# A change to a kernel

A Trainium2 kernel in raw Bass. Each change is traced through the code before it is run; then its result is given, and at the end why.

## The inputs

From the reference program:

~~~python
kernel_name = 'mk_adaln_d1_jaxref_r8_4a8789'
_drawn_inputs = setup_inputs
def setup_inputs(seed: int=0):
    np.random.seed(seed)
    _w = jnp.asarray
    def _L0_attn_setup():
        import jax, jax.numpy as jnp
        import numpy as np
        N_HEAD = 16
        key = jax.random.key(seed)
        k1, k2, k3 = jax.random.split(key, 3)
        B, T, C = (4, 256, 256)
        x = jax.random.normal(k1, (B, T, C), dtype=jnp.float32)
        w_attn = jax.random.normal(k2, (C, 3 * C), dtype=jnp.float32) * (1.0 / np.sqrt(C))
        b_attn = jnp.zeros((3 * C,), dtype=jnp.float32)
        w_proj = jax.random.normal(k3, (C, C), dtype=jnp.float32) * (1.0 / np.sqrt(C))
        b_proj = jnp.zeros((C,), dtype=jnp.float32)
        return {'x': x, 'w_attn': w_attn, 'b_attn': b_attn, 'w_proj': w_proj, 'b_proj': b_proj}
    _L0_attn_in = _L0_attn_setup()
    def _L0_ffn_setup():
        import jax, jax.numpy as jnp
        import numpy as np
        GROUP_SIZE = 64
        def ternary_quant(w_fp32, g=GROUP_SIZE):
            w = w_fp32.astype(jnp.bfloat16)
            w_g = w.reshape(-1, g)
            scale = jnp.clip(jnp.mean(jnp.abs(w_g), axis=-1, keepdims=True), 1e-08, None)
            q = jnp.clip(jnp.round(w_g / scale), -1, 1)
            w_hat = (q * scale).reshape(w.shape)
            return w + jax.lax.stop_gradient(w_hat - w)
        def rms_norm(x):
            eps = jnp.finfo(x.dtype).eps.astype(jnp.float32)
            xf = x.astype(jnp.float32)
            inv = jax.lax.rsqrt(jnp.mean(xf * xf, axis=-1, keepdims=True) + eps)
            return (xf * inv).astype(x.dtype)
        key = jax.random.key(seed)
        k1, k2, k3 = jax.random.split(key, 3)
        B, S, D = (2, 256, 256)
        H = 4 * D
        x = jax.random.normal(k1, (B, S, D), dtype=jnp.float32).astype(jnp.bfloat16)
        w_gate_up = jax.random.normal(k2, (2 * H, D), dtype=jnp.float32) * 0.02
        w_proj = jax.random.normal(k3, (D, H), dtype=jnp.float32) * 0.02
        return {'x': x, 'w_gate_up': w_gate_up, 'w_proj': w_proj}
    _L0_ffn_in = _L0_ffn_setup()
    _L0_c = _w((lambda *s: np.random.randn(*s).astype(np.float32) * 0.05)(4, 256))
    _L0_wmod = _w((lambda *s: np.random.randn(*s).astype(np.float32) * 0.05)(256, 6 * 256) * 256 ** (-0.5))
    _d = {'L0_attn_x': _L0_attn_in['x'], 'L0_attn_w_attn': _L0_attn_in['w_attn'], 'L0_attn_b_attn': _L0_attn_in['b_attn'], 'L0_attn_w_proj': _L0_attn_in['w_proj'], 'L0_attn_b_proj': _L0_attn_in['b_proj'], 'L0_ffn_w_gate_up': _L0_ffn_in['w_gate_up'], 'L0_ffn_w_proj': _L0_ffn_in['w_proj'], 'L0_c': _L0_c, 'L0_wmod': _L0_wmod}
    _x0 = _d['L0_attn_x']
    _d['L0_attn_x'] = jax.random.normal(jax.random.fold_in(jax.random.key(seed), 1), (4, 256, 256), dtype=_x0.dtype)
    del _x0
    return _d
def setup_inputs(seed=0):
    import zlib
    import numpy as np
    out = dict(_drawn_inputs(seed))
    spreads = {'L0_attn_b_attn': (0.0, 0.293), 'L0_attn_b_proj': (0.0, 0.303)}
    factors = {}
    for name, (base, spread) in spreads.items():
        noise = np.random.default_rng([zlib.crc32(name.encode()), seed]).standard_normal(out[name].shape)
        drawn = base * np.exp(spread * noise) if base else spread * noise
        out[name] = jnp.asarray(drawn.astype(out[name].dtype))
    for name, factor in factors.items():
        out[name] = (out[name] * factor).astype(out[name].dtype)
    return out
~~~

## The kernel

This version passes the check below. Parts that the changes do not touch are left out, as marked.

~~~python
from contextlib import ExitStack
import concourse.bass as bass
from concourse import mybir
F32 = mybir.dt.float32
F32R = mybir.dt.float32r
BF16 = mybir.dt.bfloat16
U16 = mybir.dt.uint16
ALU = mybir.AluOpType
ACT = mybir.ActivationFunctionType
AX = mybir.AxisListType
P = 128
BANK = 512
H = 16
# ... lines 14 to 19 left out
NU = H // 2
NRING = 3
NX = 2
QCH = 3
def plan(B, HT):
# ... lines 25 to 50 stand in the diff
        steps += [gu[0], ("pv", i, 1)]
        if ok(i + 2):
            steps.append(("v", i + 2))
        steps.append(gu[1])
        if ok(i + 1):
# ... lines 56 to 62 stand in the diff
    steps += [("gu", B - 1, u) for u in range(HT // 2)] + [("down", B - 1), ("ss", B - 1)]
    return [s for s in steps if s]
def number(steps, kinds):
    return {s: n for n, s in enumerate(s for s in steps if s[0] in kinds)}
def adaln_block(nc, x, w_attn, b_attn, w_proj, b_proj, w_gate_up, w_down, c, wmod, out):
    B, T, C = x.shape
    D = C // H
    CT = C // P
    QB = T // P
    HID = w_down.shape[1]
    HT = HID // P
    GT = 2 * HT
    GU = HT // 2
# ... lines 76 to 78 left out
    KX = KS + SHIFT_PARTS
    NQ = GT * C + CT * HID
    QW = NQ // QCH
# ... lines 82 to 89 stand in the diff
            return ctx.enter_context(nc.sbuf_tensor(name, shape, dt))
        def sem(name):
            return ctx.enter_context(nc.semaphore(name))
        xs = sb("xs", [P, B, QB, C])
        c_sb = sb("c_sb", [B, C])
        wat = sb("wat", [P, CT, 3 * C])
        wpr = sb("wpr", [P, CT, C])
        bqk_rows = sb("bqk_rows", [2, C])
        bqk_by_channel = sb("bqk_by_channel", [2, C])
        bqk = sb("bqk", [P, CT, 2])
        bv = sb("bv", [P, C])
        bpr = sb("bpr", [P, C])
        wguT = sb("wguT", [P, CT, 2 * HID], F32R)
        wdnT = sb("wdnT", [P, HT, C], F32R)
# ... lines 104 to 108 left out
        ident = sb("ident", [P, P])
        ident16 = sb("ident16", [P, P], BF16)
        maskq = sb("maskq", [P, 2, P], BF16)
# ... lines 112 to 118 stand in the diff
        gate = sb("gate", [P, B, 2, C])
        bnst = sb("bnst", [P, QB, 6])
        stat = sb("stat", [P, QB, 2])
# ... lines 122 to 125 left out
        qk32 = sb("qk32", [P, 2 * CT, T])
        qkp = sb("qkp", [P, 3, 2 * CT, T], BF16)
# ... lines 128 to 137 left out
        x1 = [sb(f"x1_{i}", [P, QB, C]) for i in range(2)]
# ... lines 139 to 143 left out
        with ExitStack() as start:
# ... lines 145 to 151 left out
            grow = early("grow", [B, 3, 2 * C])
        probs = sb("probs", [P, NU, UW])
        hb = sb("hb", [P, HT, T])
        hsq = sb("hsq", [P, HT, T])
        hp = sb("hp", [P, 2, HT, T], F32R)
        h2p = sb("h2p", [P, 2, CT, T], F32R)
        qst.append(sb("qst1", [KX, H, T], BF16))
# ... lines 159 to 166 stand in the diff
        const_zero, const_ready, vz_zero, ones_ready = (
            sem(n) for n in ("const_zero", "const_ready", "vz_zero", "ones_ready"))
        ring_full, bank_full = sem("ring_full"), sem("bank_full")
        ring_free = [sem(f"ring_free{i}") for i in range(NRING)]
        bank_free = [sem(f"bank_free{i}") for i in range(NX)]
        csil_ready, grow_ready = sem("csil_ready"), sem("grow_ready")
        wb_ready, wmask_ready, wsign_ready, wmag_ready, what_ready, wq_ready = (
# ... lines 174 to 182 stand in the diff
            sem(n) for n in ("silu_ready", "hhi_ready", "hlo_ready", "sq_ready", "rinv_ready",
                             "out_ready", "out_sent"))
        def ring(*step):
            return U[RING[step] % NRING]
        def bank(*step):
            return X[BANKS[step] % NX]
        def frees(*step):
            if step in RING:
                return ring_free[RING[step] % NRING]
            return bank_free[BANKS[step] % NX]
        def filled(eng, *step):
            if step in RING:
                eng.wait_ge(ring_full, RING[step] + 1)
            else:
                eng.wait_ge(bank_full, BANKS[step] + 1)
        def read(eng, *step):
            if step in RING:
                eng.wait_ge(frees(*step), RING[step] // NRING + 1)
            else:
                eng.wait_ge(frees(*step), BANKS[step] // NX + 1)
# ... lines 203 to 223 stand in the diff
                sp.wait_ge(parts_out, 16 * 3 * (b + 1))
# ... lines 225 to 239 stand in the diff
                for i in range(SHIFT_PARTS):
                    sp.dma_start(qst[b % 2][KS + i:KS + i + 1, :, :], mparts[:, i, :]).then_inc(shift_in, 16)
# ... lines 242 to 250 stand in the diff
                    write_parts(i + 2)
                if i >= 2:
                    send_out(i - 2)
# ... lines 254 to 256 left out
                    send_shift(i + 1)
            for b in range(B - 2, B):
                send_out(b)
# ... lines 260 to 266 stand in the diff
            for m in (ident, ident16):
                nc.gpsimd.affine_select(out=m[:, :], in_=m[:, :], compare_op=ALU.not_equal, fill=1.0, base=0,
                                        pattern=[[-1, P]], channel_multiplier=1).then_inc(const_ready, 1)
            nc.gpsimd.affine_select(out=maskq[:, :, :], in_=maskq[:, :, :], compare_op=ALU.is_ge, fill=MASKED, base=0,
# ... lines 271 to 291 stand in the diff
                pool.wait_ge(pool_step, b + 1)
                for q in range(QB):
                    nc.gpsimd.tensor_tensor(xr[:, q, :], xs[:, b, q, :], gbp[:, :], ALU.add).then_inc(xr_ready, 1)
            def scaled(i):
                mask = wmask[:, i * QW:(i + 1) * QW].rearrange("p (g n) -> p g n", n=GROUP)
                pool.wait_ge(wmask_ready, i + 1)
                nc.gpsimd.tensor_tensor(mask, mask, wscale[:, i * QG:(i + 1) * QG].unsqueeze(2).to_broadcast([P, QG, GROUP]),
                                        ALU.mult).then_inc(wmag_ready, 1)
            def hidden_low(b, u):
                n = GU * b + u
                pool.wait_ge(hhi_ready, n + 1)
                nc.gpsimd.tensor_tensor(hp[:, 1, 2 * u:2 * u + 2, :], hb[:, 2 * u:2 * u + 2, :],
                                        hp[:, 0, 2 * u:2 * u + 2, :].bitcast(F32), ALU.subtract).then_inc(hlo_ready, 1)
            def less_weights(i):
                cols = slice(i * QW, (i + 1) * QW)
                pool.wait_ge(what_ready, i + 1)
                nc.gpsimd.tensor_tensor(wmask[:, cols], wmask[:, cols], wb[:, cols], ALU.subtract)\
                    .then_inc(wmin_ready, 1)
            def square_sum(b, u):
                n = GU * b + u
                pool.wait_ge(sq_ready, n + 1)
                if u >= 2:
                    pool.wait_ge(sum_ready, GU * b + u - 1)
                if u >= 1:
                    nc.gpsimd.tensor_tensor(hsq[:, 0:2, :], hsq[:, 0:2, :], hsq[:, 2 * u:2 * u + 2, :],
                                            ALU.add).then_inc(sum_ready, 1)
                if u == GU - 1:
                    pool.wait_ge(sum_ready, GU * b + u)
                    nc.gpsimd.tensor_tensor(hsq[:, 0, :], hsq[:, 0, :], hsq[:, 1, :], ALU.add).then_inc(sum_ready, 1)
# ... lines 321 to 325 left out
            def rsqrt2(b):
                rsqrt(xn2_var, b + 1, rstd, vareps, rstd2_ready)
# ... lines 328 to 334 left out
            pool.wait_ge(rstd_ready, 2)
            pool.wait_ge(vz_zero, 2)
            nc.gpsimd.memset(kst[1][KS:KX, :, :], 1.0).then_inc(ones_ready, 1)
            pool.wait_ge(ones_ready, 2)
# ... lines 339 to 346 stand in the diff
                    rsqrt1(i + 3)
                residual(i)
                if i == 0:
# ... lines 350 to 383 stand in the diff
                nc.scalar.activation(dst.rearrange("p (d h) -> p d h", h=H), src.rearrange("p (h d) -> p d h", d=D),
                                     ACT.Copy).then_inc(done, 1)
            act.wait_ge(bqk_in, 16)
            by_channel(bqk_by_channel[:, :], bqk_rows[:, :], bqk_ordered)
            act.wait_ge(wqk_in, 16)
# ... lines 389 to 398 left out
            def modulated1(b):
                if b == 0:
                    read(act, "modc", 0)
                else:
                    filled(act, "v", b - 1)
                modulated("trA", b, 2, 0, (hT,))
            def modulated2(b):
# ... lines 406 to 408 left out
                modulated("tr2", b, 6, 4, (h2, h2p[:, 0, :, :]))
            def qk(b):
                filled(act, "qk", b)
# ... lines 412 to 428 stand in the diff
                    filled(act, "pv", b - 1, u // (NU // CT))
                nc.scalar.activation(probs[:, u, :], ring("st", b, u)[:, :, :].rearrange("p a n -> p (a n)")[:, 0:UW],
                                     ACT.Exp, scale=SCALE).then_inc(frees("st", b, u), 1)
# ... lines 432 to 448 left out
            def weight_signs(i):
                cols = slice(i * QW, (i + 1) * QW)
                act.wait_ge(wb_ready, i + 1)
                nc.scalar.activation(wsign[:, cols], wb[:, cols], ACT.Sign).then_inc(wsign_ready, 1)
            def weights(n):
# ... lines 454 to 458 left out
                else:
                    dst = wdnT[:, 2 * (n - 8):2 * (n - 8) + 2, :]
                    src = src.rearrange("p (a n) -> p a n", n=C)
                nc.scalar.activation(dst, src, ACT.Copy).then_inc(frees("wT", n), 1)
            modulated1(0)
            qk(0)
            modulated1(1)
# ... lines 466 to 485 stand in the diff
                        weights(2 * u - 1)
# ... lines 487 to 492 stand in the diff
                        silu(i - 1, u)
                        hidden_high(i - 1, u - 1)
                    hidden_high(i - 1, GU - 1)
# ... lines 496 to 505 left out
        def _(dve):
            steps = [0]
            def link(*instructions):
                for ins in instructions:
# ... lines 510 to 519 stand in the diff
                                            ALU.subtract, ALU.mult).then_inc(done, 1)
            def csil_columns():
                filled(dve, "modT")
                nc.vector.tensor_copy(bqk[:, :, :], bank("modT")[:, CT * B:CT * B + 2 * CT].rearrange("p (t s) -> p t s", s=2))
                nc.vector.tensor_copy(csT[:, :, :], bank("modT")[:, 0:CT * B].rearrange("p (t b) -> p t b", b=B))\
                    .then_inc(frees("modT"), 1)
# ... lines 526 to 531 left out
            def gates():
                filled(dve, "grow")
                raw = bank("grow")[0:B, :]
                sgn, mag, res = grow[:, 0, :], grow[:, 1, :], grow[:, 2, :]
                link(nc.vector.tensor_scalar(sgn, raw, 0.0, 2.0, ALU.is_ge, ALU.mult))
                nc.vector.scalar_tensor_tensor(mag, sgn, -1.0, raw, ALU.add, ALU.mult).then_inc(frees("grow"), 1)
                read(dve, "grow")
                link(nc.vector.tensor_scalar_max(mag, mag, 0.25))
                nc.vector.scalar_tensor_tensor(res, sgn, -1.0, mag, ALU.add, ALU.mult).then_inc(grow_ready, 1)
# ... lines 541 to 551 left out
            def threshold(i):
                mag = wmask[:, i * QW:(i + 1) * QW].rearrange("p (g n) -> p g n", n=GROUP)
                thr = wthr[:, i * QG:(i + 1) * QG]
                nc.vector.tensor_tensor(mag, mag, thr.unsqueeze(2).to_broadcast([P, QG, GROUP]),
                                        ALU.is_gt).then_inc(wmask_ready, 1)
            def signed(i):
                w = wmask[:, i * QW:(i + 1) * QW]
                dve.wait_ge(wsign_ready, i + 1)
                dve.wait_ge(wmag_ready, i + 1)
                nc.vector.tensor_tensor(w, w, wsign[:, i * QW:(i + 1) * QW], ALU.mult).then_inc(what_ready, 1)
            def plus_weights(i):
                w = wmask[:, i * QW:(i + 1) * QW]
                dve.wait_ge(wmin_ready, i + 1)
                nc.vector.tensor_tensor(w, w, wb[:, i * QW:(i + 1) * QW], ALU.add).then_inc(wq_ready, 1)
            def layernorm1(b):
                dve.wait_ge(x_in[b], 16)
                if b >= 1:
# ... lines 569 to 579 stand in the diff
                    filled(dve, "pv", b - 2, CT - 1)
                for kb in range(QB):
                    dst = vz[b % 2][:, kb, :, :].rearrange("p (j a) n -> p j (a n)", a=2)
                    src = bank("v", b)[:, kb * C:(kb + 1) * C].rearrange("p (j a n) -> p j a n", a=2, n=D)
                    bias = bv[:, :].rearrange("p (j a n) -> p j a n", a=2, n=D)
                    for a in range(2):
                        last = nc.vector.tensor_tensor(dst[:, :, 48 * a:48 * a + D], src[:, :, a, :], bias[:, :, a, :],
                                                       ALU.add)
# ... lines 588 to 603 stand in the diff
                    filled(dve, "maxT", b - 1)
                r = ring("m", b, u)
                nc.vector.tensor_reduce(nmax[:, 1, 2 * u:2 * u + 2], r[:, 0, :].rearrange("p (h n) -> p h n", n=T),
                                        axis=AX.X, op=ALU.max, negate=True)
                nc.vector.tensor_reduce(nmax[:, 0, 2 * u:2 * u + 2], r[:, 1, 0:2 * P].rearrange("p (h n) -> p h n", n=P),
                                        axis=AX.X, op=ALU.max, negate=True).then_inc(frees("m", b, u), 1)
            def shifts(b):
# ... lines 611 to 615 left out
                dve.wait_ge(shift_ready, b + 1)
                nc.vector.tensor_tensor(mparts[:, 1, :], m, mparts[:, 0, :], ALU.subtract).then_inc(frees("maxT", b), 1)
            def y(b, t):
                filled(dve, "pv", b, t)
                if b >= 1 and t == 0:
                    filled(dve, "wo", b - 1)
                link(nc.vector.reciprocal(rden[:, :], bank("pv", b, t)[:, T:2 * T]))
                nc.vector.tensor_tensor(yT[:, t, :], bank("pv", b, t)[:, 0:T], rden[:, :], ALU.mult)\
# ... lines 624 to 629 stand in the diff
                last.then_inc(frees("wo", b), 1)
# ... lines 631 to 644 stand in the diff
                    dve.wait_ge(sq_ready, GU * (b - 1) + u + 1)
                    dve.wait_ge(hlo_ready, GU * (b - 1) + u + 1)
                nc.vector.tensor_tensor(hb[:, 2 * u:2 * u + 2, :].rearrange("p a n -> p (a n)"), sg[:, u % 2, :],
                                        ring("gu", b, u)[:, 1, :], ALU.mult).then_inc(frees("gu", b, u), 1)
            def mean_square(b):
                filled(dve, "ss", b)
                nc.vector.tensor_scalar(ms[:, :], bank("ss", b)[:, 0:QB], 1.0 / HID, RMS_EPS, ALU.mult, ALU.add)\
                    .then_inc(frees("ss", b), 1)
            def output(b):
                filled(dve, "down", b)
                dve.wait_ge(rinv_ready, b + 1)
                last = [nc.vector.scalar_tensor_tensor(att[:, q, :], bank("down", b)[:, q * C:(q + 1) * C],
                                                       rinv[:, q:q + 1], gate[:, b, 1, :], ALU.mult, ALU.mult)
                        for q in range(QB)][-1]
                last.then_inc(frees("down", b), 1)
                read(dve, "down", b)
                if b >= 1:
                    dve.wait_ge(out_sent, 16 * b)
                nc.vector.tensor_tensor(ob[:, :, :], att[:, :, :], x1[b % 2][:, :, :], ALU.add).then_inc(out_ready, 1)
# ... lines 664 to 673 left out
            for n in range(3):
                part(1, n)
            values(1)
# ... lines 677 to 698 stand in the diff
                        signed(0)
# ... lines 700 to 720 stand in the diff
                    hidden(i - 1, 1)
# ... lines 722 to 748 stand in the diff
                    nc.tensor.transpose(bank("modT")[:, t * B:(t + 1) * B], c_sb[:, t * P:(t + 1) * P], ident[0:B, 0:B])
                for t in range(CT):
                    last = nc.tensor.transpose(bank("modT")[:, CT * B + 2 * t:CT * B + 2 * t + 2], bqk_by_channel[:, t * P:(t + 1) * P],
                                               ident[0:2, 0:2])
                return last
            def mod_columns(n):
# ... lines 755 to 759 left out
                for j in range(2):
                    for t in range(CT):
                        o = bank("modc", n)[:, (CT * j + t) * B:(CT * j + t + 1) * B]
                        for k in range(CT):
                            first = (3 * n + j) * C + t * P
                            last = mm(o, wmod_sb[:, k, first:first + P], csT[:, k, :], start=(k == 0), stop=(k == CT - 1))
                return last
            def gate_rows():
                pe.wait_ge(gates_in, 16)
                for n, j in enumerate((2, 5)):
                    for k in range(CT):
# ... lines 771 to 779 stand in the diff
                    for q in range(QB):
                        last = nc.tensor.transpose(bank(step, b)[:, t * T + q * P:t * T + (q + 1) * P],
                                                   xn[:, q, t * P:(t + 1) * P], ident[:, :])
# ... lines 783 to 793 left out
            def v(b):
                if b == 0:
                    pe.wait_ge(wv_in, 16)
                for q in range(QB):
                    for k in range(CT):
                        last = mm(bank("v", b)[:, q * C:(q + 1) * C], hT[:, k, q * P:(q + 1) * P], wat[:, k, 2 * C:3 * C],
                                  start=(k == 0), stop=(k == CT - 1))
# ... lines 801 to 807 stand in the diff
                mm(r[:, 0, :].rearrange("p (a n) -> p a n", n=T)[:, :, P:T], ident16[:, :], maskq[:, :, :],
                   start=False, stop=True)
                for a in range(2):
# ... lines 811 to 817 left out
                    last = nc.tensor.transpose(bank("maxT", b)[0:H, q * P:(q + 1) * P], nmax[:, q, :], ident[:, :])
# ... lines 819 to 861 left out
            def gate_up(b, u):
# ... lines 863 to 866 left out
                for g in range(2):
                    for i in range(2):
                        col = g * HID + (2 * u + i) * P
                        for n in range(2 * CT):
                            last = mm(ring("gu", b, u)[:, g, i * T:(i + 1) * T], wguT[:, n % CT, col:col + P],
                                      h2p[:, n // CT, n % CT, :], start=(n == 0), stop=(n == 2 * CT - 1))
                return last
            def down(b):
# ... lines 875 to 892 stand in the diff
                    if n < 8:
                        g, t = divmod(n, CT)
                        src = (4 * g + i) * C + t * P
                        pe.wait_ge(wq_ready, 1 if g < 2 else 2)
                    else:
                        src = GT * C + (i % 2) * HID + (2 * (n - 8) + i // 2) * P
                        pe.wait_ge(wq_ready, QCH)
# ... lines 900 to 906 stand in the diff
            for step in STEPS:
                if step in RING:
                    if RING[step] >= NRING:
                        pe.wait_ge(ring_free[RING[step] % NRING], RING[step] // NRING)
                    run[step[0]](*step[1:]).then_inc(ring_full, 1)
# ... lines 912 to 917 left out
def kernel(**inputs):
# ... lines 919 to 924 left out
    for name in INS:
        a = np.ascontiguousarray(inputs[name])
        arrays[f"in_{name}"] = a
        args.append(nc.dram_tensor(f"in_{name}", a.shape, mb.dt.from_np(a.dtype), kind="ExternalInput").ap())
    shape = arrays["in_L0_attn_x"].shape
    args.append(nc.dram_tensor("out_x", shape, mb.dt.float32, kind="ExternalOutput").ap())
# ... lines 931 to 933 left out
~~~

## The check

Each version is built for the chip and then run in the instruction-level simulator with its race detector on. The run must end, and the outputs must be finite and agree with the reference within bounds. A version can fail by a data race, a semaphore race, a deadlock, NaN or inf, wrong values, a read of memory that it has not written, or a refusal by the build. The simulator fills memory that was never written with NaN and refuses most reads of bytes that still belong to an earlier tile. The race detector takes semaphore waits and drains, with what follows from them, as order. Queue order serves between TensorE's matmuls and transposes, except in the row-tile case below; on another engine it does not order a compute instruction's write after an earlier compute instruction's read, whatever the distance. It also counts as data races, when nothing orders them, two engines on one PSUM bank and 32-partition quadrant, reads included; two matmuls from different row tiles of one tiling mode into one bank and quadrant; and two Pool instructions in which different Q7 cores both read or both write the same 16 partitions, the cores being counted from each operand's start partition. A wait on an engine's compute instruction covers its earlier compute instructions. Most reads of SBUF or PSUM bytes last written under another tensor's name are refused, padding included.

## Change 1, to the kernel above

~~~diff
--- before.py
+++ after.py
@@ -25,26 +25,21 @@
     ok = lambda b: 0 <= b < B
     steps = [("modT",), ("trA", 0), ("modc", 0), ("qk", 0), ("v", 0), ("trA", 1), ("qk", 1), ("grow",), ("modc", 1),
              ("v", 1)]
-    for u in range(NU):
-        steps.append(("m", 0, u))
-        if u < B:
-            steps.append(("gate", u))
-    steps += [("maxT", 0), ("trA", 2), ("qk", 2)]
+    steps += [("m", 0, u) for u in range(NU)] + [("maxT", 0), ("trA", 2), ("qk", 2)]
     for i in range(B):
-        if i >= 1 and ok(i + 2):
-            steps.append(("trA", i + 2))
+        last = i == B - 1
         for u in range(NU):
             steps.append(("st", i, u))
             if ok(i + 1):
                 steps.append(("m", i + 1, u))
             if u == 0 and i >= 1 and ok(i + 2):
                 steps.append(("qk", i + 2))
-            if u == 1 and ok(i - 1):
-                steps.append(("tr2", i - 1))
             if u == 2 and ok(i - 2):
                 steps += [("down", i - 2), ("ss", i - 2)]
-            if u == 5:
+            if u == 5 - last:
                 steps.append(("pv", i, 0))
+            if u == 1 + 3 * last and ok(i - 1):
+                steps.append(("tr2", i - 1))
             if u in (3, 4) and i == 1:
                 steps += [("wT", 2 * u - 2), ("wT", 2 * u - 1)]
         gu = [("gu", i - 1, u) for u in range(HT // 2)] if i >= 1 else [None] * 4
@@ -56,7 +51,10 @@
             steps.append(("maxT", i + 1))
         if i == 0:
             steps += [("wT", n) for n in range(4)]
-        steps += [("wo", i), gu[2], gu[3]]
+        steps.append(("wo", i))
+        if ok(i + 3):
+            steps.append(("trA", i + 3))
+        steps += [gu[2], gu[3]]
         if i == 1:
             steps += [("wT", n) for n in range(8, 12)]
     steps += [("down", B - 2), ("ss", B - 2), ("tr2", B - 1)]
@@ -82,8 +80,9 @@
     QG = QW // GROUP
     STEPS = plan(B, HT)
     RING = number(STEPS, ("qk", "st", "m", "gu"))
-    BANKS = number(STEPS, ("modT", "modc", "grow", "gate", "trA", "v", "pv", "wo", "down", "ss", "tr2", "maxT", "wT"))
+    BANKS = number(STEPS, ("modT", "modc", "grow", "trA", "v", "pv", "wo", "down", "ss", "tr2", "maxT", "wT"))
     scratch = nc.dram_tensor("qk_parts", (2, 3, 2, C, T), BF16, kind="Internal").ap()
+    gate_scratch = nc.dram_tensor("gates", (B, 2 * C), F32, kind="Internal").ap()
     ctx = ExitStack()
     with ctx:
         def sb(name, shape, dt=F32):
@@ -112,7 +111,6 @@
         maskk = sb("maskk", [P, 2, P], BF16)
         onesz = sb("onesz", [P, 2, 32])
         onescol = sb("onescol", [P, 1])
-        pick = sb("pick", [B, B, P])
         expo = sb("expo", [P, QB])
         csT = sb("csT", [P, CT, B])
         modc = sb("modc", [P, 8, B])
@@ -159,8 +157,9 @@
         U = [ctx.enter_context(nc.psum_tensor(f"U{i}", [P, 2, BANK], F32)) for i in range(NRING)]
         X = [ctx.enter_context(nc.psum_tensor(f"X{i}", [P, BANK], F32)) for i in range(NX)]
         x_in = [sem(f"x_in{b}") for b in range(B)]
-        c_in, wmod_in, bqk_in, wqk_in, wv_in, wpr_in, bias_in = (
-            sem(n) for n in ("c_in", "wmod_in", "bqk_in", "wqk_in", "wv_in", "wpr_in", "bias_in"))
+        c_in, wmod_in, bqk_in, wqk_in, wv_in, wpr_in, bv_in, bpr_in, gates_out, gate_in = (
+            sem(n) for n in ("c_in", "wmod_in", "bqk_in", "wqk_in", "wv_in", "wpr_in", "bv_in", "bpr_in",
+                             "gates_out", "gate_in"))
         bqk_ordered, wqk_ordered = sem("bqk_ordered"), sem("wqk_ordered")
         gates_in = sem("gates_in")
         wraw_in = [sem(f"wraw_in{i}") for i in range(QCH)]
@@ -174,9 +173,10 @@
             sem(n) for n in ("wb_ready", "wmask_ready", "wsign_ready", "wmag_ready", "what_ready", "wq_ready"))
         dve_step, pool_step = sem("dve_step"), sem("pool_step")
         var_ready, rstd_ready, xn_ready = sem("var_ready"), sem("rstd_ready"), sem("xn_ready")
+        stack_in = [sem(f"stack_in{i}") for i in range(2)]
         qkhi_ready, wmin_ready, sum_ready = sem("qkhi_ready"), sem("wmin_ready"), sem("sum_ready")
-        part_ready, parts_out, stack_in, shift_ready, shift_in = (
-            sem(n) for n in ("part_ready", "parts_out", "stack_in", "shift_ready", "shift_in"))
+        part_ready, parts_out, shift_ready, shift_in = (
+            sem(n) for n in ("part_ready", "parts_out", "shift_ready", "shift_in"))
         xn2_var, rstd2_ready, xr_ready, x1_ready, xn2_ready, h2lo_ready = (
             sem(n) for n in ("xn2_var", "rstd2_ready", "xr_ready", "x1_ready", "xn2_ready", "h2lo_ready"))
         silu_ready, hhi_ready, hlo_ready, sq_ready, rinv_ready, out_ready, out_sent = (
@@ -203,21 +203,30 @@
         block = ctx.enter_context(nc.Block())
         @block.sync
         def _(sp):
-            sp.dma_start(xs[:, 0, :, :], x[0].rearrange("(q p) c -> p q c", p=P)).then_inc(x_in[0], 16)
+            def load_x(b):
+                sp.dma_start(xs[:, b, :, :], x[b].rearrange("(q p) c -> p q c", p=P)).then_inc(x_in[b], 16)
+            def load_ternary(i):
+                src = (w_gate_up[i * QW // C * P:(i + 1) * QW // C * P, :] if i < QCH - 1 else w_down)
+                sp.dma_start(wraw[:, i * QW:(i + 1) * QW].rearrange("p (t n) -> p t n", n=C if i < QCH - 1 else HID),
+                             src.rearrange("(t p) n -> p t n", p=P)).then_inc(wraw_in[i], 16)
             wa = w_attn.rearrange("(t p) n -> p t n", p=P)
+            load_x(0)
             sp.dma_start(wqk_raw[:, :, :], wa[:, :, 0:2 * C]).then_inc(wqk_in, 16)
-            sp.dma_start(xs[:, 1, :, :], x[1].rearrange("(q p) c -> p q c", p=P)).then_inc(x_in[1], 16)
+            load_x(1)
             sp.dma_start(wat[:, :, 2 * C:3 * C], wa[:, :, 2 * C:3 * C]).then_inc(wv_in, 16)
-            for b in range(2, B):
-                sp.dma_start(xs[:, b, :, :], x[b].rearrange("(q p) c -> p q c", p=P)).then_inc(x_in[b], 16)
+            sp.dma_start(bv[:, :], b_attn[2 * C:3 * C].unsqueeze(0).to_broadcast([P, C])).then_inc(bv_in, 16)
+            load_x(2)
+            sp.dma_start(wmod_sb[:, :, 2 * C:6 * C],
+                         wmod.rearrange("(t p) n -> p t n", p=P)[:, :, 2 * C:6 * C]).then_inc(gates_in, 16)
+            load_ternary(0)
             def write_parts(b):
                 if b >= 2:
-                    sp.wait_ge(stack_in, 16 * 6 * (b - 1))
+                    sp.wait_ge(stack_in[b % 2], 16 * 6 * (b // 2))
                 for i in range(3):
                     if i == 0:
-                        sp.wait_ge(qkhi_ready, b + 1)
+                        sp.wait_ge(qkhi_ready, 2 * CT * (b + 1))
                     else:
-                        sp.wait_ge(part_ready, 3 * b + 1 + i)
+                        sp.wait_ge(part_ready, 6 * b + 4 + i)
                     sp.dma_start(scratch[b % 2, i].rearrange("s (t p) n -> p (s t) n", p=P),
                                  qkp[:, i, :, :]).then_inc(parts_out, 16)
             def read_parts(b):
@@ -225,15 +234,15 @@
                 if b >= 2:
                     filled(sp, "st", b - 2, NU - 1)
                 if b == 1:
-                    filled(sp, "gate", B - 1)
+                    filled(sp, "modc", 1)
                 row = 0
                 for n, top in ((3, 0), (2, 1), (1, 2)):
                     rows = slice(row, row + n * D)
                     sp.dma_start(qst[b % 2][rows, :, :],
-                                 scratch[b % 2, 0:n, 0].rearrange("i (d h) n -> i d (h n)", h=H)).then_inc(stack_in, 16)
+                                 scratch[b % 2, 0:n, 0].rearrange("i (d h) n -> i d (h n)", h=H)).then_inc(stack_in[b % 2], 16)
                     sp.dma_start(kst[b % 2][rows, :, :],
                                  scratch[b % 2, top:top + 1, 1].rearrange("i (d h) n -> i d (h n)", h=H)
-                                 .to_broadcast([n, D, H * T])).then_inc(stack_in, 16)
+                                 .to_broadcast([n, D, H * T])).then_inc(stack_in[b % 2], 16)
                     row += n * D
             def send_shift(b):
                 read(sp, "maxT", b)
@@ -242,9 +251,20 @@
             def send_out(b):
                 sp.wait_ge(out_ready, b + 1)
                 sp.dma_start(out[b].rearrange("(q p) c -> p q c", p=P), ob[:, :, :]).then_inc(out_sent, 16)
-            for b in range(2):
-                write_parts(b)
-                read_parts(b)
+            write_parts(0)
+            read_parts(0)
+            for i in range(1, QCH):
+                load_ternary(i)
+            load_x(3)
+            sp.wait_ge(grow_ready, 1)
+            sp.dma_start(gate_scratch[:, :], grow[:, 2, :]).then_inc(gates_out, 16)
+            write_parts(1)
+            sp.wait_ge(gates_out, 16)
+            sp.dma_start(gate[:, :, :, :].rearrange("p b a n -> p (b a n)"),
+                         gate_scratch.rearrange("b n -> (b n)").unsqueeze(0).to_broadcast([P, 2 * B * C])).then_inc(gate_in, 16)
+            read_parts(1)
+            sp.dma_start(bpr[:, :], b_proj.unsqueeze(0).to_broadcast([P, C])).then_inc(bpr_in, 16)
+            sp.dma_start(wpr[:, :, :], w_proj.rearrange("(t p) n -> p t n", p=P)).then_inc(wpr_in, 16)
             send_shift(0)
             for i in range(B):
                 if i + 2 < B:
@@ -260,7 +280,7 @@
             sp.wait_ge(out_sent, 16 * B)
         @block.gpsimd
         def _(pool):
-            zeros = (ident, ident16, maskq, maskk, onesz, pick)
+            zeros = (ident, ident16, maskq, maskk, onesz)
             for m in zeros:
                 nc.gpsimd.memset(m[:], 0.0).then_inc(const_zero, 1)
             pool.wait_ge(const_zero, len(zeros))
@@ -271,21 +291,18 @@
                                     pattern=[[0, 2], [-1, P]], channel_multiplier=1).then_inc(const_ready, 1)
             nc.gpsimd.affine_select(out=maskk[:, :, :], in_=maskk[:, :, :], compare_op=ALU.is_ge, fill=MASKED, base=0,
                                     pattern=[[0, 2], [1, P]], channel_multiplier=-1).then_inc(const_ready, 1)
-            nc.gpsimd.affine_select(out=pick[:, :, :], in_=pick[:, :, :], compare_op=ALU.not_equal, fill=1.0, base=0,
-                                    pattern=[[-1, B], [0, P]], channel_multiplier=1).then_inc(const_ready, 1)
             for a in range(2):
                 nc.gpsimd.memset(onesz[:, a, D * a:D * a + D], 1.0).then_inc(const_ready, 1)
             nc.gpsimd.memset(onescol[:, :], 1.0).then_inc(const_ready, 1)
             nc.gpsimd.memset(expo[:, :], -0.5).then_inc(const_ready, 1)
-            pool.wait_ge(const_ready, 9)
+            pool.wait_ge(const_ready, 8)
             def rsqrt(ready, count, out_, in_, done):
                 pool.wait_ge(ready, count)
                 nc.gpsimd.tensor_tensor(out_[:, :], in_[:, :], expo[:, :], ALU.pow).then_inc(done, 1)
             def residual(b):
                 if b == 0:
-                    pool.wait_ge(bias_in, 32)
-                    read(pool, "gate", B - 1)
-                    read(pool, "gate", B - 2)
+                    pool.wait_ge(bpr_in, 16)
+                    pool.wait_ge(gate_in, 16)
                 if b >= 1:
                     pool.wait_ge(x1_ready, b)
                 nc.gpsimd.tensor_tensor(gbp[:, :], gate[:, b, 0, :], bpr[:, :], ALU.mult).then_inc(pool_step, 1)
@@ -339,8 +356,9 @@
             rsqrt1(2)
             scaled(0)
             for i in range(B):
-                if i >= 1:
-                    rsqrt2(i - 1)
+                if i == 1:
+                    scaled(2)
+                    less_weights(1)
                 if i >= 2:
                     inverse_rms(i - 2)
                 if i + 3 < B:
@@ -350,34 +368,26 @@
                     less_weights(0)
                     scaled(1)
                 if i == 1:
-                    less_weights(1)
-                    scaled(2)
                     less_weights(2)
                 if i >= 1:
-                    for u in range(GU):
+                    for u in range(GU // 2):
                         hidden_low(i - 1, u)
                         square_sum(i - 1, u)
-            rsqrt2(B - 1)
+                rsqrt2(i)
+                if i >= 1:
+                    for u in range(GU // 2, GU):
+                        hidden_low(i - 1, u)
+                        square_sum(i - 1, u)
             inverse_rms(B - 2)
-            for u in range(GU):
-                hidden_low(B - 1, u)
+            for u in range(GU - 1):
                 square_sum(B - 1, u)
             inverse_rms(B - 1)
         @block.scalar
         def _(act):
             act.dma_start(c_sb[:, :], c).then_inc(c_in, 16)
             act.dma_start(bqk_rows[:, :], b_attn[0:2 * C].rearrange("(s n) -> s n", s=2)).then_inc(bqk_in, 16)
-            wm = wmod.rearrange("(t p) n -> p t n", p=P)
-            act.dma_start(wmod_sb[:, :, 0:2 * C], wm[:, :, 0:2 * C]).then_inc(wmod_in, 16)
-            act.dma_start(wmod_sb[:, :, 2 * C:6 * C], wm[:, :, 2 * C:6 * C]).then_inc(gates_in, 16)
-            act.dma_start(bv[:, :], b_attn[2 * C:3 * C].unsqueeze(0).to_broadcast([P, C])).then_inc(bias_in, 16)
-            act.dma_start(bpr[:, :], b_proj.unsqueeze(0).to_broadcast([P, C])).then_inc(bias_in, 16)
-            for i in range(QCH):
-                src = (w_gate_up[i * QW // C * P:(i + 1) * QW // C * P, :].rearrange("(t p) n -> p t n", p=P)
-                       if i < QCH - 1 else w_down.rearrange("(t p) n -> p t n", p=P))
-                act.dma_start(wraw[:, i * QW:(i + 1) * QW].rearrange("p (t n) -> p t n", n=C if i < QCH - 1 else HID),
-                              src).then_inc(wraw_in[i], 16)
-            act.dma_start(wpr[:, :, :], w_proj.rearrange("(t p) n -> p t n", p=P)).then_inc(wpr_in, 16)
+            act.dma_start(wmod_sb[:, :, 0:2 * C],
+                          wmod.rearrange("(t p) n -> p t n", p=P)[:, :, 0:2 * C]).then_inc(wmod_in, 16)
             act.wait_ge(c_in, 16)
             nc.scalar.activation(c_sb[:, :], c_sb[:, :], ACT.Silu).then_inc(csil_ready, 1)
             def by_channel(dst, src, done):
@@ -412,17 +422,11 @@
                 if b == 0:
                     read(act, "modT")
                 if b >= 1:
-                    act.wait_ge(part_ready, 3 * b)
+                    act.wait_ge(part_ready, 6 * b)
                     act.wait_ge(parts_out, 16 * 3 * b)
-                for o, done in ((qkp[:, 0, :, :], qkhi_ready), (qk32, frees("qk", b))):
-                    for t in range(2 * CT):
-                        last = nc.scalar.activation(o[:, t, :], ring("qk", b)[:, t // CT, (t % CT) * T:(t % CT + 1) * T],
-                                                    ACT.Identity, bias=bqk[:, t % CT, t // CT:t // CT + 1])
-                    last.then_inc(done, 1)
-            def gates(b):
-                filled(act, "gate", b)
-                nc.scalar.activation(gate[:, b, :, :].rearrange("p a n -> p (a n)"), bank("gate", b)[:, :],
-                                     ACT.Copy).then_inc(frees("gate", b), 1)
+                for t in range(2 * CT):
+                    nc.scalar.activation(qkp[:, 0, t, :], ring("qk", b)[:, t // CT, (t % CT) * T:(t % CT + 1) * T],
+                                         ACT.Identity, bias=bqk[:, t % CT, t // CT:t // CT + 1]).then_inc(qkhi_ready, 1)
             def probabilities(b, u):
                 filled(act, "st", b, u)
                 if b >= 1:
@@ -466,20 +470,17 @@
             qk(1)
             for i in range(QCH):
                 cast_weights(i)
-            for b in range(B):
-                gates(b)
-            for i in range(QCH):
-                weight_signs(i)
+            weight_signs(0)
             modulated1(2)
             qk(2)
+            for i in range(1, QCH):
+                weight_signs(i)
             for i in range(B):
-                if i >= 1 and i + 2 < B:
-                    modulated1(i + 2)
                 for u in range(NU):
                     probabilities(i, u)
                     if u == 0 and i >= 1 and i + 2 < B:
                         qk(i + 2)
-                    if u == 1 and i >= 1:
+                    if u == 1 + 3 * (i == B - 1) and i >= 1:
                         modulated2(i - 1)
                     if u in (3, 4) and i == 1:
                         weights(2 * u - 2)
@@ -487,6 +488,8 @@
                 if i == 0:
                     for n in range(4):
                         weights(n)
+                if i + 3 < B:
+                    modulated1(i + 3)
                 if i >= 1:
                     silu(i - 1, 0)
                     for u in range(1, GU):
@@ -510,10 +513,11 @@
                     ins.then_inc(dve_step, 1)
                 steps[0] += len(instructions)
                 dve.wait_ge(dve_step, steps[0])
-            def layernorm(src, ready, n, rsq, done):
+            def moments(src, ready):
                 link(*[nc.vector.bn_stats(bnst[:, q, :], src[:, q, :]) for q in range(QB)])
                 link(*[nc.vector.bn_aggr(stat[:, q, :], bnst[:, q, :]) for q in range(QB)])
                 nc.vector.tensor_scalar_add(vareps[:, :], stat[:, :, 1], LN_EPS).then_inc(ready, 1)
+            def normalized(src, n, rsq, done):
                 dve.wait_ge(rsq, n)
                 for q in range(QB):
                     nc.vector.tensor_scalar(xn[:, q, :], src[:, q, :], stat[:, q, 0:1], rstd[:, q:q + 1],
@@ -569,11 +573,12 @@
                     filled(dve, "trA", b - 1)
                 if b >= 4:
                     filled(dve, "tr2", b - 4)
-                layernorm(xs[:, b, :, :], var_ready, b + 1, rstd_ready, xn_ready)
+                moments(xs[:, b, :, :], var_ready)
+                normalized(xs[:, b, :, :], b + 1, rstd_ready, xn_ready)
             def values(b):
                 filled(dve, "v", b)
                 if b == 0:
-                    dve.wait_ge(bias_in, 32)
+                    dve.wait_ge(bv_in, 16)
                 if b <= 1:
                     dve.wait_ge(vz_zero, 2)
                 else:
@@ -588,16 +593,21 @@
                 last.then_inc(frees("v", b), 1)
             def part(b, n):
                 if n == 0:
+                    filled(dve, "qk", b)
+                    for t in range(2 * CT):
+                        dve.wait_ge(qkhi_ready, 2 * CT * b + CT * (t // CT + 1))
+                        ins = nc.vector.scalar_tensor_tensor(
+                            qk32[:, t, :], ring("qk", b)[:, t // CT, (t % CT) * T:(t % CT + 1) * T],
+                            bqk[:, t % CT, t // CT:t // CT + 1], qkp[:, 0, t, :], ALU.add, ALU.subtract)
+                        ins.then_inc(part_ready if t < 2 * CT - 1 else frees("qk", b), 1)
+                elif n == 1:
                     read(dve, "qk", b)
-                    dve.wait_ge(qkhi_ready, b + 1)
-                    ins = nc.vector.tensor_tensor(qk32[:, :, :], qk32[:, :, :], qkp[:, 0, :, :], ALU.subtract)
-                elif n == 1:
-                    dve.wait_ge(part_ready, 3 * b + 1)
-                    ins = nc.vector.tensor_copy(qkp[:, 1, :, :], qk32[:, :, :])
+                    dve.wait_ge(part_ready, 6 * b + 3)
+                    nc.vector.tensor_copy(qkp[:, 1, :, :], qk32[:, :, :]).then_inc(part_ready, 2)
                 else:
-                    dve.wait_ge(part_ready, 3 * b + 2)
-                    ins = nc.vector.tensor_tensor(qkp[:, 2, :, :], qk32[:, :, :], qkp[:, 1, :, :], ALU.subtract)
-                ins.then_inc(part_ready, 1)
+                    dve.wait_ge(part_ready, 6 * b + 5)
+                    nc.vector.tensor_tensor(qkp[:, 2, :, :], qk32[:, :, :], qkp[:, 1, :, :], ALU.subtract)\
+                        .then_inc(part_ready, 1)
             def maxima(b, u):
                 filled(dve, "m", b, u)
                 if b >= 1 and u == 0:
@@ -624,6 +634,7 @@
                     .then_inc(frees("pv", b, t), 1)
                 read(dve, "pv", b, t)
             def add_attention(b):
+                dve.wait_ge(gate_in, 16)
                 filled(dve, "wo", b)
                 last = [nc.vector.tensor_tensor(att[:, q, :], bank("wo", b)[:, q * C:(q + 1) * C], gate[:, b, 0, :],
                                                 ALU.mult) for q in range(QB)][-1]
@@ -631,14 +642,20 @@
                 read(dve, "wo", b)
                 dve.wait_ge(xr_ready, QB * (b + 1))
                 nc.vector.tensor_tensor(x1[b % 2][:, :, :], att[:, :, :], xr[:, :, :], ALU.add).then_inc(x1_ready, 1)
-            def layernorm2(b):
+            def moments2(b):
                 dve.wait_ge(x1_ready, b + 1)
+                moments(x1[b % 2], xn2_var)
+            def normalized2(b):
                 filled(dve, "trA", min(b + 3, B - 1))
-                layernorm(x1[b % 2], xn2_var, b + 1, rstd2_ready, xn2_ready)
+                normalized(x1[b % 2], b + 1, rstd2_ready, xn2_ready)
             def h2_low(b):
                 read(dve, "tr2", b)
                 nc.vector.tensor_tensor(h2p[:, 1, :, :], h2[:, :, :], h2p[:, 0, :, :].bitcast(F32), ALU.subtract)\
                     .then_inc(h2lo_ready, 1)
+            def hidden_low(b, u):
+                dve.wait_ge(hhi_ready, GU * b + u + 1)
+                nc.vector.tensor_tensor(hp[:, 1, 2 * u:2 * u + 2, :], hb[:, 2 * u:2 * u + 2, :],
+                                        hp[:, 0, 2 * u:2 * u + 2, :].bitcast(F32), ALU.subtract).then_inc(hlo_ready, 1)
             def hidden(b, u):
                 dve.wait_ge(silu_ready, GU * b + u + 1)
                 if b >= 1:
@@ -677,22 +694,25 @@
             for u in range(NU):
                 maxima(0, u)
             shifts(0)
+            part(2, 0)
             magnitudes(0)
             threshold(0)
             for i in range(B):
                 a, m, f, d = i + 2 < B, i + 1 < B, i >= 1, i >= 2
-                if f:
-                    layernorm2(i - 1)
                 for u in range(NU):
                     if m:
                         maxima(i + 1, u)
-                    if a and u >= 1 and u <= 3:
+                    if a and u == 1 and i >= 1:
+                        part(i + 2, 0)
+                    if a and u in (2, 3):
                         part(i + 2, u - 1)
-                    if f and u == 3:
-                        h2_low(i - 1)
-                    if d and u == 3:
+                    if u == 4 and d:
                         mean_square(i - 2)
-                        output(i - 2)
+                    if u == 5:
+                        if d:
+                            output(i - 2)
+                        if f and m:
+                            h2_low(i - 1)
                     if u == 4 and i + 3 < B:
                         layernorm1(i + 3)
                     if i == 0 and u == 4:
@@ -700,21 +720,20 @@
                     if i == 0 and u == 6:
                         magnitudes(1)
                     if i == 1 and u == 0:
-                        signed(1)
-                    if i == 1 and u == 2:
                         plus_weights(1)
+                        signed(2)
                     if u == 6:
                         y(i, 0)
-                if i == 1:
-                    signed(2)
+                if f and not m:
+                    h2_low(i - 1)
                 if i == 0:
                     plus_weights(0)
-                if f:
-                    hidden(i - 1, 0) if i != 1 else None
-                y(i, 1)
+                    threshold(1)
                 if i == 1:
                     plus_weights(2)
-                    hidden(0, 0)
+                if f:
+                    hidden(i - 1, 0)
+                y(i, 1)
                 if a:
                     values(i + 2)
                 if f:
@@ -722,27 +741,32 @@
                 if m:
                     shifts(i + 1)
                 if i == 0:
-                    threshold(1)
                     magnitudes(2)
                 add_attention(i)
+                moments2(i)
+                if i == 0:
+                    threshold(2)
+                    signed(1)
                 if f:
                     hidden(i - 1, 2)
+                normalized2(i)
+                if f:
                     hidden(i - 1, 3)
-                if i == 0:
-                    threshold(2)
-            layernorm2(B - 1)
             mean_square(B - 2)
             output(B - 2)
             h2_low(B - 1)
             for u in range(GU):
                 hidden(B - 1, u)
+                if u >= 1:
+                    hidden_low(B - 1, u - 1)
+            hidden_low(B - 1, GU - 1)
             mean_square(B - 1)
             output(B - 1)
         @block.tensor
         def _(pe):
             mm = nc.tensor.matmul
             def mod_transposed():
-                pe.wait_ge(const_ready, 9)
+                pe.wait_ge(const_ready, 8)
                 pe.wait_ge(csil_ready, 1)
                 pe.wait_ge(bqk_ordered, 1)
                 for t in range(CT):
@@ -771,9 +795,6 @@
                         last = mm(bank("grow")[0:B, n * C:(n + 1) * C], csT[:, k, :], wmod_sb[:, k, j * C:(j + 1) * C],
                                   start=(k == 0), stop=(k == CT - 1))
                 return last
-            def gate_all(b):
-                pe.wait_ge(grow_ready, 1)
-                return mm(bank("gate", b)[:, :], pick[:, b, :], grow[:, 2, :], start=True, stop=True)
             def transposed(step, b):
                 pe.wait_ge(xn_ready if step == "trA" else xn2_ready, QB * (b + 1))
                 for t in range(CT):
@@ -801,7 +822,7 @@
                 return last
             def scores(b, u):
                 q_, k_, r = qst[b % 2], kst[b % 2], ring("m", b, u)
-                pe.wait_ge(stack_in, 16 * 6 * (b + 1))
+                pe.wait_ge(stack_in[b % 2], 16 * 6 * (b // 2 + 1))
                 for a in range(2):
                     h = 2 * u + a
                     mm(r[:, 0, a * T:(a + 1) * T], q_[0:KS, h, P:T], k_[0:KS, h, :], start=(a == 0), stop=False)
@@ -875,18 +896,23 @@
                 if b == 0:
                     for n in (10, 11):
                         read(pe, "wT", n)
-                for q in range(QB):
-                    for i in range(HT):
-                        if q == 0 and i % 2 == 0:
-                            pe.wait_ge(hlo_ready, GU * b + i // 2 + 1)
+                for i in range(HT):
+                    if i % 2 == 0:
+                        pe.wait_ge(hlo_ready, GU * b + i // 2 + 1)
+                    for q in range(QB):
                         for part in range(2):
                             last = mm(bank("down", b)[:, q * C:(q + 1) * C], hp[:, part, i, q * P:(q + 1) * P],
-                                      wdnT[:, i, :], start=(i == 0 and part == 0), stop=(i == HT - 1 and part == 1))
+                                      wdnT[:, i, :], start=(i == 0 and q == 0 and part == 0),
+                                      stop=(i == HT - 1 and q == QB - 1 and part == 1))
                 return last
             def squares(b):
-                pe.wait_ge(sum_ready, GU * (b + 1))
+                tiles = (0,) if b < B - 1 else (0, 1, HT - 2, HT - 1)
+                pe.wait_ge(sq_ready, GU * (b + 1))
+                pe.wait_ge(sum_ready, GU * (b + 1) if b < B - 1 else GU * b + GU - 2)
                 for q in range(QB):
-                    last = mm(bank("ss", b)[:, q:q + 1], hsq[:, 0, q * P:(q + 1) * P], onescol[:, :], start=True, stop=True)
+                    for i in tiles:
+                        last = mm(bank("ss", b)[:, q:q + 1], hsq[:, i, q * P:(q + 1) * P], onescol[:, :],
+                                  start=(i == 0), stop=(i == tiles[-1]))
                 return last
             def weights(n):
                 for i in range(4):
@@ -900,7 +926,7 @@
                     last = nc.tensor.transpose(bank("wT", n)[:, 0:BANK // 2].bitcast(BF16)[:, i * P:(i + 1) * P],
                                                wmask[:, src:src + P], ident16[:, :])
                 return last
-            run = {"modT": mod_transposed, "modc": mod_columns, "grow": gate_rows, "gate": gate_all,
+            run = {"modT": mod_transposed, "modc": mod_columns, "grow": gate_rows,
                    "trA": lambda b: transposed("trA", b), "tr2": lambda b: transposed("tr2", b), "qk": q_and_k,
                    "v": v, "m": scores, "maxT": maxima, "st": shifted_scores, "pv": weighted_values,
                    "wo": projection, "gu": gate_up, "down": down, "ss": squares, "wT": weights}
~~~

### Trace

1. The diff, hunk by hunk.
- plan: "gate" steps go, trA(i+3) follows wo(i), and the last trip has pv at u=4 with tr2 behind it.
- Allocation: `pick` goes, `gate_scratch` arrives in DRAM; `bias_in` splits into `bv_in` and `bpr_in`; `gates_out`, `gate_in` and two `stack_in` are added.
- sync: takes over most loads, sends `grow` through DRAM into `gate`, renumbers the part waits, and guards read_parts(1) with modc 1.
- Pool: 8 constants, moved scaled/less_weights/rsqrt2, no hidden_low for the last batch.
- ACT: qk writes only `qkp[:, 0]`, with 4 increments; `gates` goes.
- DVE: part 0 reads the PSUM ring; layernorm splits; hidden_low(B-1) arrives.
- PE: per-parity stack waits, a new loop order in down, and four tiles in the last squares.

2. Part counts, with CT=2. Part 0 gives `part_ready` 3 and `frees("qk")` 1. Part 1 waits 6b+3 and adds 2, making 6b+5. Part 2 waits 6b+5 and reaches 6b+6. The sync waits `6 * b + 4 + i` are 6b+5 and 6b+6, and ACT waits 6b. All agree for b=0, 1 and 3. The increment of 2 departs from the Trainium skill's overview, which says compute semaphores increment by 1. No printed builder check refuses 2, so a small risk remains.

3. Do ACT and DVE meet in one PSUM bank during qk? ACT reads bank 0 for t=0,1 and bank 1 for t=2,3. DVE waits `2 * CT * b + CT * (t // CT + 1)`: 4b+2 before bank 0, 4b+4 before bank 1. They are disjoint in time on each bank. The instruction has one PSUM tensor, one SBUF tensor and a [P,1] scalar, which is legal.

4. Is rewriting `qk32` ordered after the old part 2 read it? DVE queue order does not count. Part(b,0) waits for ACT's qkhi increment, and ACT first waited `part_ready, 6 * b`, which includes part 2. The same path plus `parts_out` covers `qkp`. For the first batch, `bqk` reaches DVE through ACT's `read(act, "modT")`.

5. Ring progress for qk(3) at i=1: the order is st(1,0), m(2,0), qk(3), st(1,1), m(2,1), st(1,2). The last reuses qk(3)'s slot. DVE runs part(3,0) after maxima(2,1), already filled, so st(1,2) can go. For qk(2), part(2,0) precedes the loop, before the st(0,1) reuse. ACT's qk(2) needs parts_out 96; sync reaches write_parts(1) after grow_ready, which depends on grow, earlier on PE.

6. Stack semaphores: parity 0 gets 96 from batch 0, and write_parts(2) waits 96·1 before batch 2's reads can be issued. PE waits 96 for b=0,1 and 192 for b=2,3. Increments of two batches on one semaphore are ordered.

7. The gate path: grow_ready, then DMA to `gate_scratch`, then the full 16 on gates_out, then a broadcast read into `gate`. Layout (b, 2C) matches `p (b a n)`. residual(0) and add_attention wait `gate_in`; residual waits `bpr_in`. `values(0)` waits `bv_in`.

8. `grow` lies in the early region that `probs`, `hb` and `qst1` reuse. Can these be written while its DMA reads? Sync waits `gates_out, 16` before read_parts(1), closing `qst1`. The shift DMAs that st(0) is meant to use are sent by sync after that wait too. PE's shift wait is left out.

9. read_parts(1) used to wait for the last gate step, which implied ACT's cast_weights had finished, since gate banks were freed after them. Now `filled(sp, "modc", 1)` covers the `wmod_sb` reads but not cast_weights. If `wraw` shared bytes with `qst1`, the DMA could meet a cast. The early list is left out. The visible late tiles before `qst1` come to about 36 KiB without probs, so an overlap needs `wraw` to lie far into the region. This stays open but unsupported.

10. Does split layernorm keep `stat`, `rstd` and `xn` safe? Between moments2(i) and normalized2(i) only hidden, threshold and signed run, touching none of them. The next moments' links cover older DVE reads. For `xn`, normalized2(0) waits trA 3; tr2(0), tr2(1), tr2(2) are covered by h2_low's `read(dve, "tr2", b)`, which on the last trip runs just after the u loop and before normalized2(3).

11. Deadlock through Pool: normalized2(1) needs rsqrt2(1), behind hidden_low(0,0..1). Those need hidden_high(0,1), after silu(0,2), after gu 2, after wo(1). DVE has done hidden(0,0), hidden(0,1) and add_attention(1) by then. trA 3 at i=0 needs layernorm1(3), run at u=4. No loop closes.

12. Ternary order: threshold(1), scaled(1), threshold(2), signed(1) happen in or around i=0. Pool at i=1 does scaled(2), less_weights(1), then DVE plus_weights(1), signed(2), then less_weights(2), plus_weights(2). Pool's scaled(1) precedes rsqrt2(0), and DVE's threshold(1) precedes add_attention(0). wq counts reach 1, 2, 3 before wT 0–3, 4–7, 8–11.

13. Banks on the last trip: pv(3,0) needs down(1)'s slot, freed by output(1) at u=5; tr2(2) needs ss(1)'s, freed at u=4. Neither DVE step waits for pv or tr2; h2_low(2) is after the loop, and y(3,0) is at u=6.

14. `hlo_ready` now has two incrementing engines. Could DVE's batch-3 increments meet a wait for Pool's batch 2? Before them DVE runs output(2), which waits for down(2), and PE's down(2) waited 4·3=12. So Pool's 12 come first, and the same wait orders the `hp` overwrite.

15. down: one start at i=0,q=0 clears the 2 KiB bank's bits. The Trainium skill's PSUM page says a non-first matmul overwrites where the bit is clear, so q=1's first matmul overwrites and later ones add. Columns are disjoint.

16. Last squares: u=1 and u=2 bring `sum_ready` to 4b+2, matching GU·b+GU−2; tiles 0,1 hold pairs 0–2 and tiles 6,7 hold pair 3, with `sq_ready` at 16. Starting q=1 clears bits only; q=0 keeps its finished sum.

17. Constants: 2 ident, 2 masks, 2 onesz, onescol and expo make 8, matching both waits.

18. No fault follows from printed lines. The riskiest new access is DVE's PSUM read beside ACT in part 0, closed by `dve.wait_ge(qkhi_ready, 2 * CT * b + CT * (t // CT + 1))`. The remaining doubt is the weaker guard before `qst1`, whose layout is unseen. The forecast is a pass.

Verdict before the run: it passes the check (chance of passing: 77 in 100).

### Result

The version passed the check.

## Why change 1 passed

A near version deadlocked:

~~~text
DeadlockException: Deadlock detected!
simulate(): machine quiescent with 11 timeline(s) still parked — deadlock:
  Core 0: ACT waits for PE, PE waits for ACT.
  Core 0: ACT is stuck at I-539 (Activation, kernel.py:406): bank_full (Sem125) is 43 and must be >= 45. PE I-2427 (Matmult, kernel.py:868) would add 1, but comes 34 instructions after I-2393, where PE is stuck; 8 more instructions would add to it.
  Core 0: PE is stuck at I-2393 (EventSemaphore, just before kernel.py:868): bank_free1 (Sem130) is 20 and must be >= 21. ACT I-586 (Activation, kernel.py:406) would add 1, but comes 35 instructions after I-539, where ACT is stuck; 5 more instructions would add to it.
[cut]
~~~

From that version to this one:

~~~diff
--- before.py
+++ after.py
@@ -710,8 +710,8 @@
                         mean_square(i - 2)
                     if u == 5:
-                        if f:
-                            h2_low(i - 1)
                         if d:
                             output(i - 2)
+                        if f and m:
+                            h2_low(i - 1)
                     if u == 4 and i + 3 < B:
                         layernorm1(i + 3)
@@ -725,4 +725,6 @@
                     if u == 6:
                         y(i, 0)
+                if f and not m:
+                    h2_low(i - 1)
                 if i == 0:
                     plus_weights(0)
~~~

The tight place is the last trip, i=3. There `plan` issues `("down", 1)`, `("ss", 1)`, `("pv", 3, 0)`, `("tr2", 2)`, which by count are BANKS 41, 42, 43 and 44. With `NX = 2`, pv(3,0) reuses down(1)'s bank and waits for `bank_free1` 43 // 2 = 21. Only DVE's `output(1)` supplies that release. `h2_low(2)` begins with `read(dve, "tr2", b)`, and tr2(2) stands behind pv(3,0) on PE. So `output(i - 2)` must come before `h2_low(i - 1)` on that trip. Here `if f and m:` keeps the last `h2_low` out of the u loop, and `if f and not m:` places it after.

The near version ran `h2_low(i - 1)` under `if f:` ahead of `output`. Its message fits exactly: `bank_full` is 43, so steps 0 to 42 are issued; ACT needs 45, which is tr2(2); PE needs `bank_free1` 21 and has 20. The printed part does not name DVE; that it sat in h2_low(2) is likely, from the differing lines. At i=2 the order was harmless, since tr2(1) is issued at u=1, before down(0).

The rule comes from the code's bank counts and from the message.

The trace in hindsight. The forecast was right. Step 13 decided it: it traced pv(3,0) to `output(1)`, tr2(2) to ss(1)'s release, and placed h2_low(2) after the loop. Step 18 ranks part 0's PSUM read as riskiest, while the near version broke at step 13's bank order. Step 9 rested on the left-out early list, and step 8 partly on that layout and on PE's left-out shift wait. The pass settles, for the simulator, the open doubt before `qst1` and the acceptance of `.then_inc(part_ready, 2)`, which departs from the overview page's increment of 1 for compute semaphores; what the chip does with it was not run.

To carry over. When a schedule moves steps that share a rotating pair of banks, number the steps on the trip whose order differs, and check that each engine releases an earlier step's bank before it waits on a step queued behind that bank's reuse.
